# A change to a kernel

A Trainium2 kernel in raw Bass. Each change is traced through the code before it is run; then its result is given, and at the end why.

## The kernel

This version passes the check below. Parts that the changes do not touch are left out, as marked.

~~~python
# ... lines 1 to 3 stand in the diff
ALU = mybir.AluOpType
ACT = mybir.ActivationFunctionType
F32 = mybir.dt.float32
F32R = mybir.dt.float32r
I32 = mybir.dt.int32
AX = mybir.AxisListType
P = 128
EPS = 1e-5
BIG = 1000000.0
ROUND = 12582912.0
def passed(eng, sem):
    eng.sem_inc(sem)
def split_dma(eng, out, in_, parts, sem):
    even = parts // 16 * 16
    eng.dma_start(out[0:even], in_[0:even]).then_inc(sem, 16)
    eng.dma_start(out[even:parts], in_[even:parts]).then_inc(sem, 16)
def over_tiles(eng, step, n):
    step(0, 0, 0, False)
    step(1, 1, 0, False)
    with eng.Fori(1, n // 2) as i:
# ... lines 24 to 26 left out
def gps_layer(nc, x, src, dst, gnn_w, attn_l, attn_r, wq, wkv, wproj, bproj,
              gate_w, gate_b, w1, b1, w2, b2, out):
    N, D = x.shape
    H, DH = attn_l.shape
    E, _, F = w1.shape
    QH = 8
    QD = D // QH
    KC = D // P
    T, J = 125, 4
    TS = T * J
    NS = N // TS
    assert NS * TS == N and NS % 2 == 1
    CAP = -(-5 * N // (4 * E))
    T3 = 124
    TS3 = T3 * J
    ST = -(-CAP // TS3)
    ROWS = ST * TS3
    NF = F // P
# ... lines 45 to 49 left out
    table = nc.dram_tensor("graph_table", [N, TW], F32, kind="Internal").ap()
    table_l = nc.dram_tensor("alpha_l_table", [N, H], F32, kind="Internal").ap()
    NB = E * ROWS // T3
    base = ExitStack()
# ... lines 54 to 57 left out
    def sem_in(stack, name):
        return stack.enter_context(nc.semaphore(name))
    def tok(t, s, w):
        return t[bass.ds(s * TS, TS), :].rearrange("(p j) w -> p j w", j=J)
    def wide(a, n):
        dims = list(a.shape)
        names = "pjh"[:len(dims)]
        spread = a.rearrange(f"{' '.join(names[:-1])} ({names[-1]} z) -> {' '.join(names)} z", z=1)
        return spread.broadcast_to(dims + [n])
    with base:
        def sb(name, shape, dt=F32):
            return sb_in(base, name, shape, dt)
        ident = sb("ident", [P, P])
        mhalf = sb("mhalf", [P, J])
        x_sb = sb("x_sb", [T, 2, J, D])
        wv_t = sb("wv_t", [P, KC, D])
        wp_t = sb("wp_t", [P, KC, MW])
        g_sb = sb("g_sb", [P, KC, GW])
        gwc = sb("gwc", [P, KC, E])
        xl_all = sb("xl_all", [T, NS, J, E])
        row_at = sb("row_at", [T3, NB], I32)
        prob = sb("prob", [T3, NB])
# ... lines 80 to 85 stand in the diff
            def sb1(name, shape, dt=F32):
                return sb_in(ph, name, shape, dt)
            wqkvp = q_all[:, 0, N - 4 * KC * D:N].rearrange("p (n c i) -> p n c i", n=4, c=KC)
            attn_bc = q_all[:, 1, N - 2 * D:N].rearrange("p (n i) -> p n i", n=2)
            wprod = q_all[:, 1, N - 4 * D:N - 2 * D].rearrange("p (c i) -> p c i", c=KC)
            wg_raw = q_all[:, 1, N - 6 * D:N - 4 * D].rearrange("p (c i) -> p c i", c=KC)
            wg_t = q_all[:, 1, N - 8 * D:N - 6 * D].rearrange("p (c i) -> p c i", c=KC)
            whole = q_all[:, 1, N - 8 * D - P:N - 8 * D]
            same_d = q_all[:, 1, N - 8 * D - 2 * P:N - 8 * D - P]
            by_d = q_all[:, 1, N - 8 * D - 2 * P - DH:N - 8 * D - 2 * P]
            g_pair = q_all[:, 1, N - 9 * D - 2 * P - 2 * E:N - 9 * D - 2 * P]
            gate_in = q_all[:, 1, N - 10 * D - 2 * P - KC * E:N - 10 * D - 2 * P].rearrange("p (c e) -> p c e", c=KC)
            wx_f = sb1("wx_f", [P, KC, XW])
            wx_hi = sb1("wx_hi", [P, KC, XW], F32R)
# ... lines 100 to 128 left out
            s_w_in = sem_in(ph, "s_w_in")
# ... lines 130 to 168 left out
            def _(sp):
                def load_x(s, par):
                    split_dma(sp, x_sb[:, par, :, :], tok(x, s, D), T, x_in[par])
                load_x(0, 0)
                for n, w in enumerate((wq, wkv[0:D, :], wkv[D:2 * D, :], wproj)):
                    sp.dma_start(wqkvp[:, n, :, :], w.rearrange("(c p) i -> p c i", p=P)).then_inc(s_w_in, 16)
                sp.dma_start(wg_raw, gnn_w.rearrange("(c p) o -> p c o", p=P)).then_inc(s_w_in, 16)
                sp.dma_start(gate_in, gate_w.rearrange("(c p) e -> p c e", p=P)).then_inc(s_w_in, 16)
                for n, a in enumerate((attn_r, attn_l)):
                    sp.dma_start(attn_bc[:, n, :], a.rearrange("(a h) d -> a (h d)", a=1).partition_broadcast(P))\
                      .then_inc(s_w_in, 16)
                load_x(1, 1)
                def step(s, par, h, last, load):
                    if load:
                        sp.wait_ge(s_xn_ready, s + 1)
                        load_x(s + 2, par)
                    sp.wait_ge(s_tab_ready, J * (s + 1))
                    split_dma(sp, tok(table, s, TW), tab_sb[:, par, :, 0:TW], T, tab_out[par])
                    sp.dma_start(tok(table_l, s, H), tab_sb[:, par, :, TW:TW + H]).then_inc(tab_out[par], 16)
                step(0, 0, 0, False, True)
                step(1, 1, 0, False, True)
                with sp.Fori(1, (NS - 3) // 2) as i:
                    step(2 * i, 0, i, False, True)
                    step(2 * i + 1, 1, i, False, True)
                step(NS - 3, 0, (NS - 3) // 2, False, True)
                step(NS - 2, 1, 0, False, False)
                step(NS - 1, 0, 0, True, False)
                sp.wait_ge(tab_out[0], 48 * (NS // 2 + 1))
                sp.wait_ge(tab_out[1], 48 * (NS // 2))
            @block.gpsimd
            def _(pool):
                nc.gpsimd.memset(ident[:, :], 0.0).then_inc(s_ident0, 1)
                pool.wait_ge(s_ident0, 1)
                nc.gpsimd.affine_select(out=ident[:, :], in_=ident[:, :], compare_op=ALU.not_equal, fill=1.0,
                                        base=0, pattern=[[-1, P]], channel_multiplier=1).then_inc(s_ident1, 1)
                nc.gpsimd.memset(whole, 1.0)
                nc.gpsimd.memset(g_pair, 0.0).then_inc(s_prep_set, 1)
                def rstd_of(s):
                    pool.wait_ge(s_aggr, J * (s + 1))
                    pool.wait_ge(s_xn_ready, s)
                    passed(pool, s_pool_passed)
# ... lines 210 to 215 left out
                with pool.Fori(1, NS) as s:
                    rstd_of(s)
            @block.scalar
            def _(act):
                def xn_high(s, par):
                    act.wait_ge(s_xn_ready, s + 1)
                    act.activation(xn_hi[:, par, :, 0:D], xn[:, :, :], ACT.Copy).then_inc(s_xnhi_ready, 1)
                act.wait_ge(s_const1, 1)
                xn_high(0, 0)
                for n, o in enumerate((wq_hi, wk_hi, wv_t, wp_t)):
                    act.wait_ge(s_w_t, n + 1)
                    act.activation(o[:, :, 0:D], psR[n][:, :].rearrange("p (c o) -> p c o", c=KC), ACT.Copy)\
                       .then_inc(s_wsplit, 1)
                act.wait_ge(s_prep_mm, 1)
                act.activation(wg_t, psG[1][:, :].rearrange("p (c o) -> p c o", c=KC), ACT.Copy).then_inc(s_wgt, 1)
                act.wait_ge(s_wa, 4)
                act.wait_ge(s_prep, 6)
                act.activation(wx_hi[:, :, :], wx_f[:, :, :], ACT.Copy).then_inc(s_wsplit, 1)
                def step(s, par, h, last):
                    act.wait_ge(s_t_done, s + 1)
                    for c in range(KC):
                        act.activation(xt_hi[:, c, :], psT[c][:, 0:TS], ACT.Copy).then_inc(s_hit_done, 1)
# ... lines 238 to 246 left out
                    for n in range(2):
                        act.wait_ge(s_k_done, 2 * s + n + 1)
                        act.wait_ge(s_g_done, s)
                        act.activation(k_hi[:, 2 * n:2 * n + 2, :], kf[:, n, :, :], ACT.Copy).then_inc(s_khi_done, 1)
# ... lines 251 to 253 left out
                    for j in range(J):
                        act.wait_ge(s_xt_mm, J * s + j + 1)
                        if j == 0:
                            act.wait_ge(tab_out[par], 48 * h)
                            if not (isinstance(s, int) and s < 2):
                                act.wait_ge(s_xl_done, s - 1)
                        act.activation(tab_sb[:, par, j, :], psR[j][0:T, 0:XW], ACT.Copy).then_inc(s_tab_ready, 1)
                over_tiles(act, step, NS)
            @block.vector
            def _(dve):
# ... lines 264 to 268 left out
                def stats(s, par, h):
# ... lines 270 to 274 left out
                    passed(dve, s_dve_passed)
# ... lines 276 to 291 left out
                def x_logits(s, par):
                    dve.wait_ge(s_std1, s + 1)
                    dve.wait_ge(s_tab_ready, J * (s + 1))
                    nc.vector.tensor_tensor(xl_all[:, bass.ds(s, 1), :, :].rearrange("p a j e -> p (a j) e"),
# ... lines 296 to 298 left out
                nc.vector.tensor_reduce(by_d, ident[:, :].rearrange("p (a d) -> p d a", d=DH), axis=AX.X, op=ALU.add)\
# ... lines 300 to 307 left out
                dve.wait_ge(s_w_in, 16 * 8)
# ... lines 309 to 324 left out
                for n in range(2):
# ... lines 326 to 329 left out
                    nc.vector.tensor_reduce(wx_f[:, :, H * HW + n * H:H * HW + (n + 1) * H],
                                            wprod[:, :, :].rearrange("p c (h d) -> p c h d", h=H),
                                            axis=AX.X, op=ALU.add).then_inc(s_wa, 1)
# ... lines 333 to 344 left out
                def step(s, par, h, last):
# ... lines 346 to 349 left out
                    if not (isinstance(s, int) and s == 0):
# ... lines 351 to 353 left out
                    for c in range(KC):
# ... lines 355 to 357 left out
                        nc.vector.scalar_tensor_tensor(q_all[:, c, bass.ds(s * TS, TS)], psR[c][:, 0:TS], 1.0,
# ... lines 359 to 378 left out
                over_tiles(dve, step, NS)
                x_logits(NS - 1, 0)
                dve.wait_ge(s_g_done, NS)
# ... lines 382 to 384 left out
            def _(pe):
# ... lines 386 to 396 left out
                pe.wait_ge(s_w_in, 16 * 8)
# ... lines 398 to 421 left out
                for ic in range(KC):
                    for oc in range(KC):
                        at = 32 + ic * H * E + oc * 2 * E
                        ins = nc.tensor.matmul(psG[0][:, at:at + 2 * E], wg_t[:, oc, ic * P:ic * P + P], g_pair,
# ... lines 426 to 429 left out
                def step(s, par, h, last):
                    first = isinstance(s, int) and s == 0
# ... lines 432 to 477 left out
                over_tiles(pe, step, NS)
        with ExitStack() as ph, nc.Block() as block:
# ... lines 480 to 567 left out
            s_d_mm = sem_in(ph, "s_d_mm")
# ... lines 569 to 571 left out
            s_qp_done = sem_in(ph, "s_qp_done")
# ... lines 573 to 592 left out
            s_perm_set = sem_in(ph, "s_perm_set")
            x_in, idx_in = [s_x_in0, s_x_in1], [s_idx_in0, s_idx_in1]
            gat, x_out = [s_gat0, s_gat1], [s_x_out0, s_x_out1]
            NATT, NPR, NLG, NROUTE, NPLACE, NAWAY = 7, 3, 3, 11, 7, 9
            def over_steps(eng, step):
                step(0, 0, 0, 2)
                step(1, 1, 0, 2)
                with eng.Fori(1, (NS - 3) // 2) as i:
                    step(2 * i, 0, i, 2)
                    step(2 * i + 1, 1, i, 2)
                step(NS - 3, 0, (NS - 3) // 2, 2)
                step(NS - 2, 1, (NS - 3) // 2, 1)
                step(NS - 1, 0, NS // 2, 0)
            @block.sync
# ... lines 607 to 612 stand in the diff
                    split_dma(sp, x_sb[:, par, :, :], tok(x, s, D), T, x_in[par])
                load(0, 0)
                load(1, 1)
                sp.wait_ge(s_c_zero, 1)
                sp.dma_start(bias_a[0:1, 0:D], bproj.rearrange("(a n) -> a n", a=1)).then_inc(s_c_in, 16)
                sp.dma_start(bias_b[1:2, 0:D], bproj.rearrange("(a n) -> a n", a=1)).then_inc(s_c_in, 16)
                sp.dma_start(gate_bc[:, :], gate_b.rearrange("(a e) -> a e", a=1).partition_broadcast(T))\
                  .then_inc(s_c_in, 16)
                def step(s, par, h, ahead):
                    sp.wait_ge(s_x2_ready, 2 * (s + 1))
                    split_dma(sp, tok(out, s, D), xd[:, par, :, :], T, x_out[par])
                    if ahead == 2:
# ... lines 625 to 630 stand in the diff
                    sp.wait_ge(x_out[par], 32 * n)
            @block.gpsimd
            def _(pool):
                def gather(s, par, n):
                    pool.wait_ge(idx_in[par], 32 * n)
                    passed(pool, s_pool_passed)
                    for j in range(J):
                        pool.indirect_dma_start(out=gl[:, par, j, :], out_offset=None, in_=table_l,
                                                in_offset=bass.IndirectOffsetOnAxis(ap=isrc[:, par, j:j + 1], axis=0))\
                            .then_inc(gat[par], 16)
                    for j in range(J):
                        pool.indirect_dma_start(out=gx[:, par, j, :], out_offset=None, in_=table,
                                                in_offset=bass.IndirectOffsetOnAxis(ap=idst[:, par, j:j + 1], axis=0))\
# ... lines 644 to 650 left out
                for j in range(J):
                    for c in range(KC):
                        at = spread_at[:, j, c, :].rearrange("p (h d) -> p h d", d=QD)
                        nc.gpsimd.affine_select(out=at, in_=at, compare_op=ALU.not_equal, fill=1.0,
                                                base=-(j * (P // J) + c * (QH // KC)),
                                                pattern=[[-1, QH // KC], [0, QD]], channel_multiplier=1)
                nc.gpsimd.affine_select(out=before[:, :], in_=before[:, :], compare_op=ALU.is_gt, fill=0.0,
                                        base=0, pattern=[[1, T]], channel_multiplier=-1)
                nc.gpsimd.memset(ones[:, :], 1.0)
                nc.gpsimd.memset(eps2[:, :], EPS)
                nc.gpsimd.iota(desc[:, :, :], [[0, J], [-1, E]], base=E, channel_multiplier=0,
                               allow_small_or_imprecise_dtypes=True)
                nc.gpsimd.iota(val[:, 0, :], [[1, J]], base=1 - TS, channel_multiplier=J,
                               allow_small_or_imprecise_dtypes=True)
                nc.gpsimd.iota(upto[:, 0:T3], [[1, T3]], base=0, channel_multiplier=0,
                               allow_small_or_imprecise_dtypes=True)
                nc.gpsimd.iota(upto[:, T3:T3 + NB], [[1, NB]], base=0, channel_multiplier=0,
                               allow_small_or_imprecise_dtypes=True)
                nc.gpsimd.memset(cum[:, 0, :], 0.0)
                nc.gpsimd.memset(seen[:, :], 0.0).then_inc(s_c_set, 1)
                pool.wait_ge(s_c_set, 2)
                nc.gpsimd.iota(seen[0:1, :], [[ROWS, E]], base=0, channel_multiplier=0,
                               allow_small_or_imprecise_dtypes=True).then_inc(s_c_set, 1)
                gather(1, 1, 1)
                def step(s, par, h, ahead):
                    if ahead == 2:
# ... lines 677 to 682 stand in the diff
                    act.wait_ge(s_gt_mm, KC)
                    act.activation(gt_sb[:, c, :], psB[c][:, 0:D], ACT.Copy).then_inc(s_gt_sb_done, 1)
                for c in range(KC):
                    act.wait_ge(s_mixw_mm, KC)
                    act.activation(mix_w[:, c, :], psM[:, KC + c, 0:MW], ACT.Copy).then_inc(s_mixw_set, 1)
                def att_exp(s):
                    act.wait_ge(s_att, NATT * s + 4)
                    act.activation(att2[:, :, :], att2[:, :, :], ACT.Exp).then_inc(s_att_exp, 1)
                def root(s):
                    act.wait_ge(s_aggr2, J * (s + 1))
                    act.wait_ge(s_rstd2, s)
                    act.activation(std[:, :], mv[:, :, 1], ACT.Sqrt, bias=eps2[:, :]).then_inc(s_std2, 1)
                def logit_exp(s):
                    act.wait_ge(s_route, NROUTE * s + 3)
                    act.activation(lex[:, :, :], lex[:, :, :], ACT.Exp).then_inc(s_l_exp, 1)
                def one_hots(s):
# ... lines 699 to 701 left out
                    act.activation(nval[:, :, :], val[:, :, :], ACT.Copy, scale=-1.0).then_inc(s_away, 1)
                    passed(act, s_act_passed)
# ... lines 704 to 710 left out
                    passed(act, s_act_passed)
# ... lines 712 to 717 left out
                def step(s, par, h, ahead):
                    root(s)
                    logit_exp(s)
                    if ahead > 0:
# ... lines 722 to 727 left out
            def _(dve):
# ... lines 729 to 749 left out
                def den_of(s):
                    dve.wait_ge(s_d_mm, s + 1)
# ... lines 752 to 755 left out
                def q_scaled(s):
                    dve.wait_ge(s_mix_mm, 2 * s)
                    for c in range(KC):
                        dve.wait_ge(s_b_mm, KC * s + c + 1)
                        nc.vector.tensor_tensor(qp[:, c, :], psB[c][:, 0:TS], q_all[:, c, bass.ds(s * TS, TS)], ALU.mult)\
                          .then_inc(s_qp_done, 1)
                def att_scores(s, par, n):
# ... lines 763 to 769 left out
                    nc.vector.tensor_reduce(atm[:, :], att2[:, :, :], axis=AX.X, op=ALU.max).then_inc(s_att, 1)
# ... lines 771 to 773 left out
                def att_sum(s, par):
                    dve.wait_ge(s_att_exp, s + 1)
                    nc.vector.tensor_reduce(atm[:, :], att2[:, :, :], axis=AX.X, op=ALU.add).then_inc(s_att, 1)
# ... lines 777 to 789 left out
                def base_of(s, par, n):
# ... lines 791 to 796 left out
                    nc.vector.tensor_tensor(lb[:, :, :], pr4[:, :, DH:HW],
                                            xl_all[:, bass.ds(s, 1), :, :].rearrange("p a j e -> p (a j) e"), ALU.add)\
                      .then_inc(s_lb_done, 1)
                def rows_of(s, par, h):
# ... lines 801 to 813 left out
                    passed(dve, s_dve_passed)
# ... lines 815 to 825 left out
                def choose(s):
                    dve.wait_ge(s_lg, NLG * (s + 1))
                    nc.vector.tensor_reduce(lmax[:, :], lg[:, :, :], axis=AX.X, op=ALU.max).then_inc(s_route, 1)
# ... lines 829 to 834 left out
                    nc.vector.tensor_reduce(wmax[:, :], eqm[:, :, :], axis=AX.X, op=ALU.max).then_inc(s_route, 1)
# ... lines 836 to 844 left out
                def place(s):
                    dve.wait_ge(s_l_exp, s + 1)
                    nc.vector.tensor_reduce(lsum[:, :], lex[:, :, :], axis=AX.X, op=ALU.add).then_inc(s_route, 1)
# ... lines 848 to 855 left out
                    nc.vector.tensor_reduce(slotf[:, :], picked[:, :, :], axis=AX.X, op=ALU.add).then_inc(s_route, 1)
# ... lines 857 to 873 left out
                def step(s, par, h, ahead):
                    rows_of(s, par, h)
                    if ahead > 0:
# ... lines 877 to 879 left out
                    if ahead > 0:
                        q_scaled(s + 1)
                    if ahead > 0:
                        att_scores(s + 1, 1 - par, h + par + 1)
                    place(s)
                    if ahead > 0:
# ... lines 886 to 911 left out
                dve.wait_ge(s_perm_mm, NS)
# ... lines 913 to 916 left out
                nc.vector.scalar_tensor_tensor(row_at[:, :], psP[0:T3, 0:NB], -1.0, vacant[:, :], ALU.add, ALU.add)
            @block.tensor
            def _(pe):
# ... lines 920 to 924 left out
                def q_ksum(s):
                    pe.wait_ge(s_den_max, s)
                    if not (isinstance(s, int) and s < 2):
                        pe.wait_ge(s_route, NROUTE * (s - 2) + 9)
                    n = 0
                    for j in range(J):
                        for c in range(KC):
                            ins = nc.tensor.matmul(psD[:, 0:T], ksum_at[:, c, j, :], q_all[:, c, bass.ds(s * TS + j * T, T)],
                                                   start=n == 0, stop=n == J * KC - 1)
                            n += 1
                    ins.then_inc(s_d_mm, 1)
# ... lines 936 to 958 left out
                def den_spread(s):
                    pe.wait_ge(s_den_inv, s + 1)
                    pe.wait_ge(s_qp_done, KC * s)
# ... lines 962 to 966 left out
                def mix(s):
                    pe.wait_ge(s_qp_done, KC * (s + 1))
                    pe.wait_ge(s_x2_ready, 2 * s)
                    if not (isinstance(s, int) and s == 0):
# ... lines 971 to 978 left out
                def positions(s, ahead):
                    pe.wait_ge(s_cum_done, J * (s + 1))
                    pe.wait_ge(s_route, NROUTE * s)
                    pe.wait_ge(s_den_max, s + 2 if ahead > 0 else NS)
# ... lines 983 to 985 left out
                def listed(s, last):
                    pe.wait_ge(s_at_ready, 3 * J * (s + 1))
                    for j in range(J):
                        ins = nc.tensor.matmul(psP[0:T3, 0:2 * NB], at_row[:, j, :],
                                               at_block[:, j, :, :].rearrange("p n b -> p (n b)"),
                                               start=isinstance(s, int) and s == 0 and j == 0, stop=last and j == J - 1)
                    ins.then_inc(s_perm_mm, 1)
                def step(s, par, h, ahead):
                    if not (isinstance(s, int) and s == 0):
                        listed(s - 1, False)
                    if ahead > 0:
                        den_spread(s + 1)
                    positions(s, ahead)
                    if ahead > 0:
                        mix(s + 1)
                    if ahead > 1:
                        q_ksum(s + 2)
                pe.wait_ge(s_c_set, 3)
                den_spread(0)
                pe.wait_ge(s_mixw_set, KC)
                pe.wait_ge(s_dve_setup, 9)
                q_ksum(1)
# ... lines 1008 to 1056 stand in the diff
            s_w2hi = sem_in(ph, "s_w2hi")
            s_w2lo = sem_in(ph, "s_w2lo")
            s_xr_in0 = sem_in(ph, "s_xr_in0")
            s_xr_in1 = sem_in(ph, "s_xr_in1")
            s_xr_in2 = sem_in(ph, "s_xr_in2")
            s_xr_in3 = sem_in(ph, "s_xr_in3")
            s_stats = sem_in(ph, "s_stats")
            s_aggr = sem_in(ph, "s_aggr")
            s_std_ready = sem_in(ph, "s_std_ready")
            s_rstd_ready = sem_in(ph, "s_rstd_ready")
            s_nmr_ready = sem_in(ph, "s_nmr_ready")
            s_xn_ready = sem_in(ph, "s_xn_ready")
            s_t_done = sem_in(ph, "s_t_done")
            s_hit = sem_in(ph, "s_hit")
            s_lot = sem_in(ph, "s_lot")
            s_h_mm = sem_in(ph, "s_h_mm")
            s_hf_ready = sem_in(ph, "s_hf_ready")
            s_hhi_ready = sem_in(ph, "s_hhi_ready")
            s_hlo_ready = sem_in(ph, "s_hlo_ready")
            s_w2_mm = sem_in(ph, "s_w2_mm")
            s_yb_done = sem_in(ph, "s_yb_done")
            s_ys_done = sem_in(ph, "s_ys_done")
            s_limits_done = sem_in(ph, "s_limits_done")
            s_fin_done = sem_in(ph, "s_fin_done")
# ... lines 1081 to 1087 stand in the diff
            s_sc1 = sem_in(ph, "s_sc1")
            s_eps_set = sem_in(ph, "s_eps_set")
            s_b1_t = sem_in(ph, "s_b1_t")
# ... lines 1091 to 1096 stand in the diff
                    body(e, False)
                body(E - 1, True)
            def is_first(e, st):
                return isinstance(e, int) and e == 0 and st == 0
            @block.sync
            def _(sp):
                def load_w(e):
                    w1e = w1[bass.ds(e, 1), :, :].rearrange("a (c p) f -> p (a c) f", p=P)
# ... lines 1105 to 1114 stand in the diff
                            for sem in (s_w1hi, s_w1lo, s_w2hi, s_w2lo):
                                sp.wait_ge(sem, NF * (e + 1))
                            load_w(e + 1)
                over_experts(sp, body)
                sp.wait_ge(sc[0], 16 * J * (NG // 2))
                sp.wait_ge(sc[1], 16 * J * (NG // 2))
# ... lines 1121 to 1136 stand in the diff
                    nc.gpsimd.tensor_copy(to_i[:, par, :], row_at[:, bass.ds(J * (n - 1), J)]).then_inc(s_to, 1)
                    pool.wait_ge(s_to, n)
                    pool.wait_ge(s_o_ready, n)
                    passed(pool, s_pool_passed)
                    for j in range(J):
                        pool.indirect_dma_start(out=out, in_=o_sb[:, par, j, :], in_offset=None,
                                                out_offset=bass.IndirectOffsetOnAxis(ap=to_i[:, par, j:j + 1], axis=0),
                                                bounds_check=N - 1, oob_is_err=False).then_inc(sc[par], 16)
                for g in range(ST):
                    gather(g, g)
                def body(e, last):
                    for st in range(ST):
                        if not is_first(e, st):
                            scatter(ST * e + st, 1 - st % 2, e * (ST // 2) + (st - 1) // 2)
                            if not (last and st > 0):
                                gather(ST * e + st + ST - 1, (st - 1) % ST)
                over_experts(pool, body)
                scatter(NG, 1, NG // 2 - 1)
# ... lines 1155 to 1165 stand in the diff
                    act.wait_ge(s_rstd_ready, g)
                    act.activation(std[:, :], mv[:, :, 1], ACT.Sqrt, bias=eps_c[0:T3, :]).then_inc(s_std_ready, 1)
                def normal(g, slot):
                    act.wait_ge(s_nmr_ready, g + 1)
                    act.wait_ge(s_t_done, g)
                    for j in range(J):
                        ins = act.activation(xn3[:, j, :], xr[:, slot, j, :], ACT.Identity, bias=nmr[:, j:j + 1],
                                             scale=rstd[:, j:j + 1])
                    ins.then_inc(s_xn_ready, 1)
                def high_t(g, par):
                    act.wait_ge(s_t_done, g + 1)
# ... lines 1177 to 1190 stand in the diff
                        act.wait_ge(s_limits_done, 2 * (n - 1))
                        act.wait_ge(s_fin_done, n - 1)
                    act.wait_ge(s_yb_done, 2 * (n - 1) + pair + 1)
                    for j in range(2 * pair, 2 * pair + 2):
                        ins = act.activation(ys[:, j, :], yb[:, j, :], ACT.Copy, scale=prob[:, bass.ds(J * (n - 1) + j, 1)])
                    ins.then_inc(s_ys_done, 1)
                def body(e, last):
                    for st in range(ST):
                        g, par = ST * e + st, st % 2
                        end = last and st == ST - 1
                        for f in range(NF):
                            act.wait_ge(s_h_mm, NF * g + f + 1)
                            if not (is_first(e, st) and f < 4):
                                act.wait_ge(s_hlo_ready, NF * g + f - 3)
                                act.wait_ge(s_w2_mm, NF * g + f - 3)
                            passed(act, s_act_passed)
                            act.activation(h_hi[:, f % 4, :], psH[f % 2][:, 0:TS3], ACT.Relu,
                                           bias=b1_sb[:, bass.ds(e * NF + f, 1)]).then_inc(s_hhi_ready, 1)
                            act.activation(hf[:, f % 4, :], psH[f % 2][:, 0:TS3], ACT.Relu,
                                           bias=b1_sb[:, bass.ds(e * NF + f, 1)]).then_inc(s_hf_ready, 1)
# ... lines 1211 to 1216 left out
                            if f == 4 and not end:
                                normal(g + 1, (st + 1) % ST)
                            if f == 6 and not end:
                                high_t(g + 1, 1 - par)
                            if st == ST - 1 and not last:
                                split_w1(f, e + 2)
                                if f >= LAG:
                                    act.wait_ge(s_w2_mm, NF * g + f - LAG + 1)
                                    split_w2(f - LAG, e + 2)
                            if st == 0 and f < LAG and not is_first(e, 0):
                                act.wait_ge(s_w2_mm, NF * g - LAG + f + 1)
                                split_w2(NF - LAG + f, e + 1)
                over_experts(act, body)
                for pair in range(2):
# ... lines 1231 to 1238 stand in the diff
                    nc.vector.tensor_tensor(w1_lo[:, :, f * P:(f + 1) * P], w1_raw[:, :, f * P:(f + 1) * P],
                                            w1_hi[:, :, f * P:(f + 1) * P].bitcast(F32), ALU.subtract).then_inc(s_w1lo, 1)
                def split_w2(f, n):
                    dve.wait_ge(s_w2hi, NF * (n - 1) + f + 1)
                    nc.vector.tensor_tensor(w2_lo[:, f, :], w2_raw[:, f, :], w2_hi[:, f, :].bitcast(F32),
                                            ALU.subtract).then_inc(s_w2lo, 1)
                def stats(g, slot, n):
                    dve.wait_ge(xr_in[slot], 16 * J * n)
                    for j in range(J):
                        nc.vector.bn_stats(st6[:, j, :], xr[:, slot, j, :]).then_inc(s_stats, 1)
                    dve.wait_ge(s_xn_ready, g)
                    dve.wait_ge(s_stats, J * (g + 1))
                    passed(dve, s_dve_passed)
                    for j in range(J):
                        nc.vector.bn_aggr(mv[:, j, :], st6[:, j, :]).then_inc(s_aggr, 1)
                def scales(g):
                    dve.wait_ge(s_std_ready, g + 1)
                    nc.vector.reciprocal(rstd[:, :], std[:, :]).then_inc(s_rstd_ready, 1)
                    dve.wait_ge(s_rstd_ready, g + 1)
                    nc.vector.scalar_tensor_tensor(nmr[:, :], mv[:, :, 0], -1.0, rstd[:, :], ALU.mult, ALU.mult)\
                      .then_inc(s_nmr_ready, 1)
                def low_t(g, par):
                    for c in range(KC):
# ... lines 1262 to 1273 stand in the diff
                    nc.vector.tensor_scalar(top[:, :, :], ys[:, :, :], 1e4, 1e4, ALU.is_ge, ALU.mult)\
                      .then_inc(s_limits_done, 1)
                    nc.vector.tensor_scalar(bottom[:, :, :], ys[:, :, :], -1e4, 1e4, ALU.is_le, ALU.mult)\
                      .then_inc(s_limits_done, 1)
                def finite(n):
                    nc.vector.tensor_scalar(fin[:, :, :], ys[:, :, :], 0.0, 0.0, ALU.mult, ALU.is_equal)\
                      .then_inc(s_fin_done, 1)
                    dve.wait_ge(s_limits_done, 2 * n)
                    dve.wait_ge(s_o_ready, n - 1)
                    nc.vector.tensor_tensor(yc[:, :, :], top[:, :, :], bottom[:, :, :], ALU.subtract).then_inc(s_yz_done, 1)
                def keep_finite(n):
                    dve.wait_ge(s_yz_done, n)
                    dve.wait_ge(s_fin_done, n)
                    passed(dve, s_dve_passed)
                    nc.vector.copy_predicated(yc[:, :, :], fin[:, :, :], ys[:, :, :]).then_inc(s_yp_done, 1)
                def sums(n, par, slot, used):
                    dve.wait_ge(sc[par], 16 * J * used)
                    dve.wait_ge(s_yp_done, n)
                    nc.vector.tensor_tensor(o_sb[:, par, :, :], yc[:, :, :], xr[:, slot, :, :], ALU.add)\
                      .then_inc(s_o_ready, 1)
                def with_bias(n, par, e):
                    dve.wait_ge(s_ys_done, 2 * (n - 1))
                    dve.wait_ge(s_w2_mm, NF * n)
                    for pair in range(2):
                        nc.vector.tensor_tensor(yb[:, 2 * pair:2 * pair + 2, :],
                                                psY[par][pair][0:T3, :].rearrange("p (j d) -> p j d", j=2),
                                                b2_bc[:, bass.ds(e, 1), :].broadcast_to([T3, 2, D]),
                                                ALU.add).then_inc(s_yb_done, 1)
                def body(e, last):
                    for st in range(ST):
                        g, par = ST * e + st, st % 2
                        end = last and st == ST - 1
                        after = not is_first(e, st)
                        for f in range(NF):
# ... lines 1308 to 1313 left out
                            nc.vector.tensor_tensor(h_lo[:, f % 4, :], hf[:, f % 4, :], h_hi[:, f % 4, :].bitcast(F32),
# ... lines 1315 to 1317 left out
                            if f == 0 and not end:
                                stats(g + 1, (st + 1) % ST, e + 1 + (st + 1) // ST)
# ... lines 1320 to 1329 left out
                            if f == 7 and after:
                                sums(g, 1 - par, (st - 1) % ST, e * (ST // 2) + (st - 1) // 2)
                            if st == ST - 1 and not last:
                                split_w1(f, e + 2)
# ... lines 1334 to 1338 left out
                with_bias(NG, 1, E - 1)
                limits(NG)
                finite(NG)
                keep_finite(NG)
                sums(NG, 1, ST - 1, NG // 2 - 1)
            @block.tensor
            def _(pe):
                def transposes(g):
                    pe.wait_ge(s_xn_ready, g + 1)
                    pe.wait_ge(s_hit, KC * g)
                    pe.wait_ge(s_lot, KC * g)
                    for c in range(KC):
                        for j in range(J):
# ... lines 1352 to 1358 stand in the diff
                def second(e, st, f):
                    g, par = ST * e + st, st % 2
                    if f == 0 and not (isinstance(e, int) and e == 0 and st < 2):
                        pe.wait_ge(s_yb_done, 2 * (g - 1))
                    if st == 0:
                        pe.wait_ge(s_w2hi, NF * e + f + 1)
                        pe.wait_ge(s_w2lo, NF * e + f + 1)
                    pe.wait_ge(s_hhi_ready, NF * g + f + 1)
                    pe.wait_ge(s_hlo_ready, NF * g + f + 1)
                    for j in range(J):
                        for n, (hh, w) in enumerate(((h_hi, w2_hi), (h_hi, w2_lo), (h_lo, w2_hi))):
                            ins = nc.tensor.matmul(psY[par][j // 2][0:T3, (j % 2) * D:(j % 2 + 1) * D],
                                                   hh[:, f % 4, j * T3:(j + 1) * T3], w[:, f, :],
# ... lines 1372 to 1374 left out
                def body(e, last):
                    for st in range(ST):
                        g, par = ST * e + st, st % 2
                        for f in range(NF):
# ... lines 1379 to 1387 left out
                            n = 0
                            for w, xt in ((w1_hi, xt_hi), (w1_lo, xt_hi), (w1_hi, xt_lo)):
                                for kc in range(KC):
                                    ins = nc.tensor.matmul(psH[f % 2][:, 0:TS3], w[:, kc, f * P:(f + 1) * P],
                                                           xt[:, par, kc, :], start=n == 0, stop=n == 3 * KC - 1)
                                    n += 1
                            ins.then_inc(s_h_mm, 1)
                            if f == 6 and not (last and st == ST - 1):
                                transposes(g + 1)
                            if f >= 2:
                                second(e, st, f - 2)
                            elif not is_first(e, st):
                                second(e if st else e - 1, (st - 1) % ST, NF + f - 2)
# ... lines 1401 to 1406 stand in the diff
def kernel(**inputs):
    import numpy as _np
    import concourse.bacc as _bacc
    from concourse import mybir as _mybir
    from concourse.bass_utils import run_bass_kernel_spmd as _run
    nc = _bacc.Bacc("TRN2", target_bir_lowering=False, num_devices=1)
    arrays, args = {}, []
    for name in _INS:
        a = _np.ascontiguousarray(inputs[name])
        arrays[f"in_{name}"] = a
        args.append(nc.dram_tensor(f"in_{name}", a.shape, _mybir.dt.from_np(a.dtype), kind="ExternalInput").ap())
    out = nc.dram_tensor("out_0", arrays["in_x"].shape, _mybir.dt.float32, kind="ExternalOutput").ap()
    gps_layer(nc, *args, out)
    r = _run(nc, [arrays], core_ids=[0])
    return r.results[0]["out_0"]
~~~

## The check

Each version is built for the chip and then run in the instruction-level simulator with its race detector on. The run must end, and the outputs must be finite and agree with the reference within bounds. A version can fail by a data race, a semaphore race, a deadlock, NaN or inf, wrong values, a read of memory that it has not written, or a refusal by the build. The simulator fills memory that was never written with NaN and refuses most reads of bytes that still belong to an earlier tile.

## Change 1, to the kernel above

~~~diff
--- before.py
+++ after.py
@@ -1,3 +1,4 @@
+import math
 from contextlib import ExitStack
 import concourse.bass as bass
 from concourse import mybir
@@ -80,6 +81,7 @@
         s_pool_passed = sem_in(base, "s_pool_passed")
         s_dve_passed = sem_in(base, "s_dve_passed")
         s_act_passed = sem_in(base, "s_act_passed")
+        s_first_in = sem_in(base, "s_first_in")
         late = ExitStack()
         q_all = sb_in(late, "q_all", [P, KC, N])
         with ExitStack() as ph, nc.Block() as block:
@@ -607,6 +609,19 @@
             def _(sp):
                 def idx(t, s):
                     return t[bass.ds(s * TS, TS)].rearrange("(p j) -> p j", j=J)
+                def first_expert():
+                    sp.wait_ge(s_qp_done, KC * (NS - 3))
+                    sp.wait_ge(s_d_mm, NS - 3)
+                    w1_end, w2_end = KC * F, KC * F + NF * D
+                    b2_end, b1_end = w2_end + E * D, w2_end + E * D + P
+                    sp.dma_start(q_all[:, 0, 0:w1_end].rearrange("p (c f) -> p c f", c=KC),
+                                 w1[0:1, :, :].rearrange("a (c p) f -> p (a c) f", p=P)).then_inc(s_first_in, 16)
+                    sp.dma_start(q_all[:, 0, w1_end:w2_end].rearrange("p (c d) -> p c d", c=NF),
+                                 w2[0:1, :, :].rearrange("a (c p) d -> p (a c) d", p=P)).then_inc(s_first_in, 16)
+                    split_dma(sp, q_all[:, 0, w2_end:b2_end].rearrange("p (a n) -> p a n", a=1),
+                              b2.rearrange("(a e) d -> a (e d)", a=1).partition_broadcast(T3), T3, s_first_in)
+                    sp.dma_start(q_all[0:E * NF, 0, b2_end:b1_end], b1.rearrange("e (c p) -> (e c) p", p=P))\
+                      .then_inc(s_first_in, 16)
                 def load(s, par):
                     sp.dma_start(isrc[:, par, :], idx(src, s)).then_inc(idx_in[par], 16)
                     sp.dma_start(idst[:, par, :], idx(dst, s)).then_inc(idx_in[par], 16)
@@ -625,6 +640,8 @@
                         sp.wait_ge(s_xg_done, s + 1)
                         sp.wait_ge(gat[par], 32 * J * (h + 1))
                         load(s + 2, par)
+                    if ahead == 2 and isinstance(s, int) and s == NS - 3:
+                        first_expert()
                 over_steps(sp, step)
                 for par in range(2):
                     n = NS // 2 + (1 - par)
@@ -677,6 +694,8 @@
                         pool.wait_ge(s_pr, NPR * s + 1)
                         gather(s + 2, par, h + 2)
                 over_steps(pool, step)
+                pool.wait_ge(s_qp_done, KC * (NS - 3))
+                nc.gpsimd.memset(q_all[0:T3, 0, KC * F + NF * D + E * D + P:KC * F + NF * D + E * D + P + ST * J * D], 0.0)
             @block.scalar
             def _(act):
                 for c in range(KC):
@@ -1008,49 +1027,56 @@
                 mix(0)
                 over_steps(pe, step)
                 listed(NS - 1, True)
-        late.close()
-        late.close()
         with ExitStack() as ph, nc.Block() as block:
             def sb3(name, shape, dt=F32):
                 return sb_in(ph, name, shape, dt)
+            space = q_all[:, :, :].rearrange("p c n -> p (c n)")
+            used = [0]
+            def carve(parts, *dims):
+                n = math.prod(dims)
+                a = space[0:parts, used[0]:used[0] + n]
+                used[0] += n
+                assert used[0] <= KC * N
+                names = "abc"[:len(dims)]
+                if len(dims) == 1:
+                    return a
+                return a.rearrange(f"p ({' '.join(names)}) -> p {' '.join(names)}", **dict(zip(names, dims)))
             NG = E * ST
-            wraw = sb3("wraw", [P, KC * F + NF * D])
+            wraw = carve(P, KC * F + NF * D)
             w1_raw = wraw[:, 0:KC * F].rearrange("p (c f) -> p c f", c=KC)
             w2_raw = wraw[:, KC * F:].rearrange("p (c d) -> p c d", c=NF)
             w1_hi = sb3("w1_hi", [P, KC, F], F32R)
             w1_lo = sb3("w1_lo", [P, KC, F], F32R)
             w2_hi = sb3("w2_hi", [P, NF, D], F32R)
             w2_lo = sb3("w2_lo", [P, NF, D], F32R)
-            b1_rows = sb3("b1_rows", [E * NF, P])
+            b2_bc = carve(T3, E, D)
+            b1_rows = carve(E * NF, P)
             b1_sb = sb3("b1_sb", [P, E * NF])
-            b2_bc = sb3("b2_bc", [T3, E, D])
-            xr = sb3("xr", [T3, ST, J, D])
+            xr = carve(T3, ST, J, D)
             st6 = sb3("st6c", [T3, J, 6])
             mv = sb3("mvc", [T3, J, 2])
             std = sb3("std", [T3, J])
             rstd = sb3("rstdc", [T3, J])
             nmr = sb3("nmrc", [T3, J])
             eps_c = sb3("eps_c", [P, 1])
-            xn3 = sb3("xn3", [T3, J, D])
+            xn3 = carve(T3, J, D)
             xt_hi = sb3("xt3_hi", [P, 2, KC, TS3], F32R)
             xt_lo = sb3("xt3_lo", [P, 2, KC, TS3], F32R)
-            hf = sb3("hf", [P, 4, TS3])
+            hf = carve(P, 4, TS3)
             h_hi = sb3("h_hi", [P, 4, TS3], F32R)
             h_lo = sb3("h_lo", [P, 4, TS3], F32R)
-            yb = sb3("yb", [T3, J, D])
-            ys = sb3("ys", [T3, J, D])
-            top = sb3("top", [T3, J, D])
-            bottom = sb3("bottom", [T3, J, D])
-            yc = sb3("yc", [T3, J, D])
+            yb = carve(T3, J, D)
+            ys = carve(T3, J, D)
+            top = carve(T3, J, D)
+            bottom = carve(T3, J, D)
+            yc = carve(T3, J, D)
             fin = sb3("fin", [T3, J, D], I32)
-            o_sb = sb3("o_sb", [T3, 2, J, D])
+            o_sb = carve(T3, 2, J, D)
             from_i = sb3("from_i", [T3, ST, J], I32)
             to_i = sb3("to_i", [T3, 2, J], I32)
             psX = [ps_in(ph, f"psX3{c}", [P, 512]) for c in range(KC)]
             psH = [ps_in(ph, f"psH{c}", [P, 512]) for c in range(2)]
             psY = [[ps_in(ph, f"psY{p}{c}", [P, 512]) for c in range(J // 2)] for p in range(2)]
-            s_b_in = sem_in(ph, "s_b_in")
-            s_b2_in = sem_in(ph, "s_b2_in")
             s_w_in = sem_in(ph, "s_w_in")
             s_w1hi = sem_in(ph, "s_w1hi")
             s_w1lo = sem_in(ph, "s_w1lo")
@@ -1081,7 +1107,6 @@
             s_yz_done = sem_in(ph, "s_yz_done")
             s_yp_done = sem_in(ph, "s_yp_done")
             s_o_ready = sem_in(ph, "s_o_ready")
-            s_xr_clear = sem_in(ph, "s_xr_clear")
             s_from = sem_in(ph, "s_from")
             s_to = sem_in(ph, "s_to")
             s_sc0 = sem_in(ph, "s_sc0")
@@ -1091,6 +1116,11 @@
             s_b1_set = sem_in(ph, "s_b1_set")
             xr_in, sc = [s_xr_in0, s_xr_in1, s_xr_in2, s_xr_in3], [s_sc0, s_sc1]
             LAG = 3
+            def loaded(eng, n):
+                if isinstance(n, int) and n == 1:
+                    eng.wait_ge(s_first_in, 80)
+                else:
+                    eng.wait_ge(s_w_in, 32 * (n - 1))
             def over_experts(eng, body):
                 body(0, False)
                 with eng.Fori(1, E - 1) as e:
@@ -1105,10 +1135,6 @@
                     w2e = w2[bass.ds(e, 1), :, :].rearrange("a (c p) d -> p (a c) d", p=P)
                     sp.dma_start(w1_raw, w1e).then_inc(s_w_in, 16)
                     sp.dma_start(w2_raw, w2e).then_inc(s_w_in, 16)
-                sp.dma_start(b1_rows[:, :], b1.rearrange("e (c p) -> (e c) p", p=P)).then_inc(s_b_in, 16)
-                load_w(0)
-                sp.dma_start(b2_bc[:, :, :], b2.rearrange("(a e) d -> a (e d)", a=1).partition_broadcast(T3)
-                             ).then_inc(s_b2_in, 16)
                 def body(e, last):
                     for st in range(ST):
                         if st == 1 and not last:
@@ -1121,16 +1147,17 @@
             @block.gpsimd
             def _(pool):
                 def gather(g, slot):
-                    if not isinstance(g, int) or g >= ST:
+                    if isinstance(g, int) and g < ST:
+                        at = row_at[:, J * g:J * (g + 1)]
+                    else:
+                        at = from_i[:, slot, :]
                         pool.wait_ge(s_o_ready, g - ST + 1)
-                    else:
-                        pool.wait_ge(s_xr_clear, g + 1)
-                    nc.gpsimd.tensor_copy(from_i[:, slot, :], row_at[:, bass.ds(J * g, J)]).then_inc(s_from, 1)
-                    pool.wait_ge(s_from, g + 1)
-                    passed(pool, s_pool_passed)
+                        nc.gpsimd.tensor_copy(at, row_at[:, bass.ds(J * g, J)]).then_inc(s_from, 1)
+                        pool.wait_ge(s_from, g - ST + 1)
+                        passed(pool, s_pool_passed)
                     for j in range(J):
                         pool.indirect_dma_start(out=xr[:, slot, j, :], out_offset=None, in_=out,
-                                                in_offset=bass.IndirectOffsetOnAxis(ap=from_i[:, slot, j:j + 1], axis=0),
+                                                in_offset=bass.IndirectOffsetOnAxis(ap=at[:, j:j + 1], axis=0),
                                                 bounds_check=N - 1, oob_is_err=False).then_inc(xr_in[slot], 16)
                 def scatter(n, par, used):
                     pool.wait_ge(sc[par], 16 * J * used)
@@ -1155,11 +1182,11 @@
             @block.scalar
             def _(act):
                 def split_w1(f, n):
-                    act.wait_ge(s_w_in, 32 * n)
+                    loaded(act, n)
                     act.activation(w1_hi[:, :, f * P:(f + 1) * P], w1_raw[:, :, f * P:(f + 1) * P], ACT.Copy)\
                        .then_inc(s_w1hi, 1)
                 def split_w2(f, n):
-                    act.wait_ge(s_w_in, 32 * n)
+                    loaded(act, n)
                     act.activation(w2_hi[:, f, :], w2_raw[:, f, :], ACT.Copy).then_inc(s_w2hi, 1)
                 def root(g):
                     act.wait_ge(s_aggr, J * (g + 1))
@@ -1177,14 +1204,14 @@
                     for c in range(KC):
                         act.activation(xt_hi[:, par, c, :], psX[c][:, 0:TS3], ACT.Copy).then_inc(s_hit, 1)
                 act.wait_ge(s_eps_set, 1)
+                for f in range(NF):
+                    split_w1(f, 1)
+                act.wait_ge(s_b1_t, 1)
+                act.activation(b1_sb[:, :], psY[0][0][:, 0:E * NF], ACT.Copy).then_inc(s_b1_set, 1)
                 root(0)
                 normal(0, 0)
                 high_t(0, 0)
-                act.wait_ge(s_b1_t, 1)
-                act.activation(b1_sb[:, :], psY[0][0][:, 0:E * NF], ACT.Copy).then_inc(s_b1_set, 1)
                 act.wait_ge(s_b1_set, 1)
-                for f in range(NF):
-                    split_w1(f, 1)
                 def times_prob(n, pair):
                     if pair == 0:
                         act.wait_ge(s_yp_done, n - 1)
@@ -1231,8 +1258,6 @@
                     times_prob(NG, pair)
             @block.vector
             def _(dve):
-                for g in range(ST):
-                    nc.vector.memset(xr[:, g, :, :], 0.0).then_inc(s_xr_clear, 1)
                 nc.vector.memset(eps_c[:, :], EPS).then_inc(s_eps_set, 1)
                 def split_w1(f, n):
                     dve.wait_ge(s_w1hi, NF * (n - 1) + f + 1)
@@ -1262,12 +1287,12 @@
                         dve.wait_ge(s_hit, KC * g + c + 1)
                         nc.vector.tensor_tensor(xt_lo[:, par, c, :], psX[c][:, 0:TS3], xt_hi[:, par, c, :].bitcast(F32),
                                                 ALU.subtract).then_inc(s_lot, 1)
+                for f in range(NF):
+                    split_w1(f, 1)
                 stats(0, 0, 1)
                 scales(0)
                 low_t(0, 0)
-                for f in range(NF):
-                    split_w1(f, 1)
-                dve.wait_ge(s_b2_in, 16)
+                dve.wait_ge(s_first_in, 80)
                 dve.wait_ge(s_b1_set, 1)
                 def limits(n):
                     dve.wait_ge(s_ys_done, 2 * n)
@@ -1352,7 +1377,7 @@
                             ins = nc.tensor.transpose(psX[c][:, j * T3:(j + 1) * T3], xn3[:, j, c * P:(c + 1) * P],
                                                       ident[0:T3, 0:T3])
                     ins.then_inc(s_t_done, 1)
-                pe.wait_ge(s_b_in, 16)
+                pe.wait_ge(s_first_in, 80)
                 nc.tensor.transpose(psY[0][0][:, 0:E * NF], b1_rows[:, :], ident[0:E * NF, 0:E * NF]).then_inc(s_b1_t, 1)
                 transposes(0)
                 pe.wait_ge(s_b1_set, 1)
@@ -1401,6 +1426,7 @@
                 over_experts(pe, body)
                 for f in range(NF - 2, NF):
                     second(E - 1, ST - 1, f)
+        late.close()
 _INS = ["x", "src", "dst", "L0_gnn_weight", "L0_gnn_attn_l", "L0_gnn_attn_r", "L0_mix_Wq", "L0_mix_Wkv",
         "L0_mix_Wproj", "L0_mix_bproj", "L0_ffn_gate_w", "L0_ffn_gate_b", "L0_ffn_w1", "L0_ffn_b1",
         "L0_ffn_w2", "L0_ffn_b2"]
~~~

### Trace

1. The hunks in order.
 - `import math` is added.
 - `s_first_in` is a new semaphore in `base`.
 - Sync gains `first_expert()`: five DMAs into `q_all[:, 0, 0:b1_end]`, called at `s == NS - 3`.
 - GpSimd gains a wait on `s_qp_done` and a memset of a `q_all` range.
 - `late.close()` moves after the third block, and many of its buffers become `carve` views of `q_all`.
 - `s_b_in`, `s_b2_in` and `s_xr_clear` go.
 - `loaded` replaces the `s_w_in` waits.
 - `load_w(0)` and the bias loads leave the third block.
 - `gather` reads `row_at` directly for `g < ST`.
 - ScalarE and VectorE run `split_w1(f, 1)` earlier.
 - Waits of 80 replace the bias waits.

2. Sizes. `psR[n]` seen as `(c o)` with 512 columns suggests D=256, KC=2. The branch at `f == 7` needs NF of at least 8, so F=1024 is likely. In `psG[0]`, `at = 32 + ...` suggests E=8. `xr_in` has four entries and ST is used as even, so ST=4. Then CAP lies in 1489..1984, and N, an odd multiple of 500, is 10500, 11500 or 12500. The exact N is not printed.

3. Does `carve` line up with the prefetch? `wraw` takes 2048+2048=4096, `b2_bc` 2048 (to 6144), `b1_rows` 128 (to 6272), `xr` 4·4·256=4096 (to 10368). In `first_expert`, w1_end=2048, w2_end=4096, b2_end=6144, b1_end=6272, in the same order. The memset starts at KC·F+NF·D+E·D+P=6272 and runs ST·J·D=4096. The rest: `xn3` 1024, `hf` 1984, five 1024 buffers, `o_sb` 2048, total 20544 words. Each candidate gives KC·N of at least 21000, so the assert holds. Slices at `q_all[:, 0, ...]` stay inside row 0, since 10368 is below N.

4. Does the prefetch overwrite Q values still to be read? The readers printed are `q_scaled` and `q_ksum`, both at columns s·TS onward. `sp.wait_ge(s_qp_done, KC * (NS - 3))` means `q_scaled` 0..NS-4 have completed; `sp.wait_ge(s_d_mm, NS - 3)` says the same of `q_ksum`. What remains starts at column (NS-3)·500 = N-1500, at least 9000. The DMAs end at 6272. Disjoint.

5. Does the GpSimd memset keep the same distance? It ends at 10368, and the wait added before it is only on `s_qp_done`. The matmul reads are covered by the chain: `q_scaled(s)` waits `s_b_mm`, whose producer follows `den_spread(s)`, which waits `s_den_inv` s+1, after `den_of(s)` with its wait on `s_d_mm` s+1. By that wait alone, columns still live start at N-1500: 11000 for N=12500, which clears 10368; 10000 for N=11500 and 9000 for N=10500, which would overlap the tile NS-3. So this point turns on N. The wait chosen and the round 12500 agree with each other; the printed lines do not prove it. Open risk.

6. Can these waits hang? Sync reaches `first_expert` after `s_x2_ready` of 2(NS-2), so `q_scaled(NS-4)` is long issued. The condition `isinstance(s, int) and s == NS - 3` is met by one call, after the `Fori`. GpSimd waits after all its gathers, and nothing waits for it within that block. No cycle.

7. Count `s_first_in`: w1 16, w2 16, `split_dma` with T3=124 gives rows 0..111 and 112..123, 16 each, b1 16: total 80. Every waiter takes 80, the full sum, so the Trainium skill's warning about partial counts of DMAs sharing a semaphore does not bite. The semaphore lives in `base`, so it survives into the third block while the transfers are in flight.

8. Shapes: the b2 destination is [P,1,2048] sliced to T3 rows against a [T3,1,2048] broadcast; w1 is [128,2,1024] on both sides; b1 is 64×128 into `q_all[0:64]`. All are fp32 on Sync with no cast.

9. `loaded(eng, n)` counts. Expert 0 is n=1: wait 80. `load_w(e + 1)` in body e brings `s_w_in` to 32(e+1). `split_w1(f, e + 2)` waits 32(e+1); `split_w2(..., e + 1)` waits 32e. At e=0 that is 32 for expert 1; in the last body n=E waits 32(E-1), the final total. In the `Fori` e starts at 1, so n is at least 2 and taking the else branch is right. The calls to `split_w2(f, 1)` are in left-out lines; they too go through `loaded`.

10. VectorE `split_w1` reads `w1_raw` after `s_w1hi`, itself after the 80. `with_bias` reads `b2_bc` after VectorE's own wait of 80. PE reads `b1_rows` after 80. Every moved read has its producer.

11. `gather` for g=0..3 uses `row_at[:, J*g:J*(g+1)]`, written by VectorE at the end of the second block; the older GpSimd copy read it across the same block boundary. For later g, `s_from` counts from 1: g=4 waits 1, g=31 waits 28, one increment each. Slot reuse waits `s_o_ready` g-ST+1, which follows the earlier gather of that slot, so `from_i` and `xr` are free.

12. Removal of `s_xr_clear`: rows skipped by `bounds_check` need a finite value. The memset over `q_all[0:T3, 0, 6272:10368]` supplies zeros before the block ends, and the DMAs come in the next block. Other carved buffers hold old finite Q data and are written before use as before.

13. Reordering. ScalarE: eight `split_w1`, wait `s_b1_t`, copy, `root(0)`. PE makes `s_b1_t` after 80 alone, then waits `s_xn_ready` 1 in `transposes(0)`. VectorE: eight `split_w1`, `stats(0, 0, 1)`, `scales(0)`, `low_t`. `root(0)` waits `s_aggr` 4 from `stats`, `normal` waits `s_nmr_ready`, `high_t` waits `s_t_done`. All forward; PE's later wait on `s_b1_set` follows ScalarE's copy. No cycle.

14. Space: in the third block `q_all` stays, 100000 bytes at N=12500. The private buffers left are four weights of 8 KiB, four of 7936 bytes, `fin` 4 KiB and small ones, about 68 KiB. The base buffers printed are some 20 KiB. Near 190 KiB against about 208 usable, with slack over 5 KiB. `late.close()` still falls after `ph` closes, in stack order.

15. Forecast: counts, layout and order agree. The riskiest new access is the GpSimd memset against the last three Q tiles; the wait `s_qp_done` of KC·(NS-3) closes it if N is 12500. If N were smaller, a data race could come first. A pass is the more likely result.

Verdict before the run: it passes the check (chance of passing: 82 in 100).

### Result

The version passed the check. It also gave the right result on a Trainium2 chip.

## Why change 1 passed

A near version read memory that it had not written, or went out of bounds:

~~~text
RuntimeError: Attempt to read data for sbuf tensor q_all (id: 16) accessed memory that's potentially conflicting with
  - w1_hi (line 56, 
~~~

From that version to this one:

~~~diff
--- before.py
+++ after.py
@@ -1028,5 +1028,4 @@
                 over_steps(pe, step)
                 listed(NS - 1, True)
-        late.close()
         with ExitStack() as ph, nc.Block() as block:
             def sb3(name, shape, dt=F32):
~~~

The place that could break most easily is the lifetime of `q_all`. The third block now takes `wraw`, `b2_bc`, `b1_rows`, `xr`, `o_sb` and others as `carve` views of `space = q_all[:, :, :].rearrange("p c n -> p (c n)")`. It also allocates real buffers through `sb3`, and `w1_hi` is the first of them.

The version after the change has no `late.close()` ahead of `with ExitStack() as ph, nc.Block() as block:`. Its only printed one follows `second(E - 1, ST - 1, f)`, so `q_all` stays allocated while its views are in use and `w1_hi` gets other bytes.

The near version differs by one line: a `late.close()` ahead of that block. It frees `q_all`, yet the views still name its addresses. The message says a read of `q_all` "accessed memory that's potentially conflicting with" `w1_hi`: `w1_hi` had been placed on the freed bytes. The list is cut off after `w1_hi`, and which read met it first is not printed. A likely one is the read of `w1_raw` in `split_w1`.

The rule comes from the code and the message: a view does not keep its tensor allocated. The passing kernel before the change closed `late` there safely, since its third block used its own `sb3` buffers.

The trace in hindsight. The deciding fact is listed in step 1 ("`late.close()` moves after the third block") and stands in passing in step 14: "in the third block `q_all` stays" and `late.close()` "still falls after `ph` closes". The trace used it for space and stack order, without naming the overlap of a freed `q_all` with `w1_hi`. Step 15 instead called the GpSimd memset the riskiest access.

Step 9 says of the left-out calls `split_w2(f, 1)` that "they too go through `loaded`". That holds for ScalarE; VectorE's `split_w2` waits on `s_w2hi`.

The sizes in step 2 (D, F, E, ST) are inferred. Step 5 left N open: with those sizes the memset ends at 10368, clear of N-1500 = 11000 only at N=12500. The pass fits that N but does not print it. Step 5's chain through `den_of` rests on left-out lines.

To carry over. When a change turns a later block's buffers into views of an earlier tensor, check that the tensor's stack closes after the last use of those views, and that no allocation made while they are in use can land on its bytes.
